# Scheduling waits in the GpSimd stream for the low-part subtractions of the two-layer graph attention kernel

A Trainium2 kernel in raw Bass, reviewed for correctness before it was run.

## The reference

~~~python
import numpy as np
import jax
import jax.numpy as jnp
def _softmax(x, axis=-1):
    return jax.nn.softmax(x, axis=axis)
def _gelu(x):
    return jax.nn.gelu(x, approximate=True)
def _silu(x):
    return jax.nn.silu(x)
def _sigmoid(x):
    return jax.nn.sigmoid(x)
def _layernorm(x, axis=-1, eps=1e-05):
    m = jnp.mean(x, axis=axis, keepdims=True)
    v = jnp.var(x, axis=axis, keepdims=True)
    return (x - m) / jnp.sqrt(v + eps)
def _scatter_add(tgt, idx, src, axis=0):
    return tgt.at[idx].add(src)
def _segment_sum(src, seg, n):
    return jax.ops.segment_sum(src, seg, n)
kernel_name = 'mk_adj_resnorm_d2_adj_r2_b2a982'
def setup_inputs(seed: int=0):
    np.random.seed(seed)
    _w = jnp.asarray
    def _rec_inputs():
        import jax
        import jax.numpy as jnp
        _gk = jax.random.key(seed)
        x = -0.0001538 + 1 * jax.random.normal(jax.random.fold_in(_gk, 1), (64, 128, 384), jnp.float32)
        _a = jax.random.bernoulli(jax.random.fold_in(_gk, 2), 0.03125, (64, 128, 128))
        _a = jnp.logical_or(_a, jnp.eye(128, dtype=bool))
        adj = _a
        return (x, adj)
    x, adj = _rec_inputs()
    def _L0_gnn_setup():
        import jax, jax.numpy as jnp
        import numpy as np
        B, S, H = (4, 1024, 384)
        NUM_HEADS = 6
        HEAD_SIZE = H // NUM_HEADS
        NEG = -9000000000000000.0
        def _heads(x):
            b, s, _ = x.shape
            return x.reshape(b, s, NUM_HEADS, HEAD_SIZE).transpose(0, 2, 1, 3)
        key = jax.random.key(seed)
        ks = jax.random.split(key, 10)
        seq_inputs = jax.random.normal(ks[0], (B, S, H), dtype=jnp.float32)
        gm = jax.random.randint(ks[1], (B, S, S), 0, 2) > 0
        graph_mask = gm | jnp.eye(S, dtype=bool)[None]
        sc = 1.0 / np.sqrt(H)
        Wq = jax.random.normal(ks[2], (H, H), dtype=jnp.float32) * sc
        bq = jnp.zeros((H,), dtype=jnp.float32)
        Wk = jax.random.normal(ks[3], (H, H), dtype=jnp.float32) * sc
        bk = jnp.zeros((H,), dtype=jnp.float32)
        Wv = jax.random.normal(ks[4], (H, H), dtype=jnp.float32) * sc
        bv = jnp.zeros((H,), dtype=jnp.float32)
        Wf = jax.random.normal(ks[5], (H, H), dtype=jnp.float32) * sc
        bf = jnp.zeros((H,), dtype=jnp.float32)
        return {'seq_inputs': seq_inputs, 'Wq': Wq, 'bq': bq, 'Wk': Wk, 'bk': bk, 'Wv': Wv, 'bv': bv, 'Wf': Wf, 'bf': bf, 'graph_mask': graph_mask}
    _L0_gnn_all = _L0_gnn_setup()
    _L0_gnn_in = {k: v for k, v in _L0_gnn_all.items() if k in ('Wq', 'bq', 'Wk', 'bk', 'Wv', 'bv', 'Wf', 'bf')}
    del _L0_gnn_all
    def _L1_gnn_setup():
        import jax, jax.numpy as jnp
        import numpy as np
        ATT_HEAD = 12
        IN_DIM = 384
        OUT_DIM = IN_DIM // ATT_HEAD
        LEAKY_ALPHA = 0.2
        B, N = (8, 256)
        key = jax.random.key(seed)
        ks = jax.random.split(key, 8)
        feat_in = jax.random.normal(ks[0], (B, N, IN_DIM), dtype=jnp.float32)
        adj = jax.random.randint(ks[1], (B, N, N), 0, 2) > 0
        lim_W = float(np.sqrt(6.0 / (IN_DIM + OUT_DIM)))
        W = jax.random.uniform(ks[2], (ATT_HEAD, IN_DIM, OUT_DIM), minval=-lim_W, maxval=lim_W, dtype=jnp.float32)
        b = jnp.zeros((OUT_DIM,), dtype=jnp.float32)
        lim_w = float(np.sqrt(6.0 / (OUT_DIM + 1)))
        w_src = jax.random.uniform(ks[3], (ATT_HEAD, OUT_DIM, 1), minval=-lim_w, maxval=lim_w, dtype=jnp.float32)
        w_dst = jax.random.uniform(ks[4], (ATT_HEAD, OUT_DIM, 1), minval=-lim_w, maxval=lim_w, dtype=jnp.float32)
        std_H = float(np.sqrt(2.0 / (IN_DIM + IN_DIM)))
        H_w = jax.random.normal(ks[5], (IN_DIM, IN_DIM), dtype=jnp.float32) * std_H
        H_b = jax.random.normal(ks[6], (IN_DIM,), dtype=jnp.float32) * 0.01
        return {'feat_in': feat_in, 'adj': adj, 'W': W, 'b': b, 'w_src': w_src, 'w_dst': w_dst, 'H_w': H_w, 'H_b': H_b}
    _L1_gnn_all = _L1_gnn_setup()
    _L1_gnn_in = {k: v for k, v in _L1_gnn_all.items() if k in ('W', 'b', 'w_src', 'w_dst', 'H_w', 'H_b')}
    del _L1_gnn_all
    return {'x': x, 'adj': adj, 'L0_gnn_Wq': _L0_gnn_in['Wq'], 'L0_gnn_bq': _L0_gnn_in['bq'], 'L0_gnn_Wk': _L0_gnn_in['Wk'], 'L0_gnn_bk': _L0_gnn_in['bk'], 'L0_gnn_Wv': _L0_gnn_in['Wv'], 'L0_gnn_bv': _L0_gnn_in['bv'], 'L0_gnn_Wf': _L0_gnn_in['Wf'], 'L0_gnn_bf': _L0_gnn_in['bf'], 'L1_gnn_W': _L1_gnn_in['W'], 'L1_gnn_b': _L1_gnn_in['b'], 'L1_gnn_w_src': _L1_gnn_in['w_src'], 'L1_gnn_w_dst': _L1_gnn_in['w_dst'], 'L1_gnn_H_w': _L1_gnn_in['H_w'], 'L1_gnn_H_b': _L1_gnn_in['H_b']}
def reference(x, adj, L0_gnn_Wq, L0_gnn_bq, L0_gnn_Wk, L0_gnn_bk, L0_gnn_Wv, L0_gnn_bv, L0_gnn_Wf, L0_gnn_bf, L1_gnn_W, L1_gnn_b, L1_gnn_w_src, L1_gnn_w_dst, L1_gnn_H_w, L1_gnn_H_b):
    import jax
    import jax.numpy as jnp
    def _L0_gnn_ref(seq_inputs, Wq, bq, Wk, bk, Wv, bv, Wf, bf, graph_mask):
        import jax, jax.numpy as jnp
        import numpy as np
        B, S, H = (4, 1024, 384)
        NUM_HEADS = 6
        HEAD_SIZE = H // NUM_HEADS
        NEG = -9000000000000000.0
        def _heads(x):
            b, s, _ = x.shape
            return x.reshape(b, s, NUM_HEADS, HEAD_SIZE).transpose(0, 2, 1, 3)
        q = _heads(seq_inputs @ Wq + bq)
        k = _heads(seq_inputs @ Wk + bk)
        v = _heads(seq_inputs @ Wv + bv)
        scores = jnp.einsum('bhqd,bhkd->bhqk', q, k) / np.sqrt(HEAD_SIZE)
        bias = jnp.where(graph_mask, 0.0, NEG)[:, None]
        probs = jax.nn.softmax(scores + bias, axis=-1)
        ctx = jnp.einsum('bhqk,bhkd->bhqd', probs, v)
        ctx = ctx.transpose(0, 2, 1, 3).reshape(seq_inputs.shape[0], seq_inputs.shape[1], H)
        return ctx @ Wf + bf
    def _L1_gnn_ref(feat_in, adj, W, b, w_src, w_dst, H_w, H_b):
        import jax, jax.numpy as jnp
        import numpy as np
        ATT_HEAD = 12
        IN_DIM = 384
        OUT_DIM = IN_DIM // ATT_HEAD
        LEAKY_ALPHA = 0.2
        B, N = (8, 256)
        h = jnp.einsum('bnd,ade->bane', feat_in, W)
        th = jnp.tanh(h)
        attn_src = jnp.einsum('bane,aeo->bano', th, w_src)
        attn_dst = jnp.einsum('bane,aeo->bano', th, w_dst)
        attn = attn_src + jnp.swapaxes(attn_dst, 2, 3)
        attn = jnp.where(attn >= 0, attn, LEAKY_ALPHA * attn)
        mask = ~adj[:, None, :, :]
        attn = jnp.where(mask, jnp.float32(-999.0), attn)
        attn = jax.nn.softmax(attn, axis=-1)
        feat_out = jnp.einsum('banm,bame->bane', attn, h) + b
        feat_out = jnp.swapaxes(feat_out, 1, 2).reshape(feat_in.shape[0], feat_in.shape[1], -1)
        feat_out = jax.nn.elu(feat_out)
        gate = jax.nn.sigmoid(feat_in @ H_w.T + H_b)
        return gate * feat_out + (1.0 - gate) * feat_in
    x = _layernorm(x + _L0_gnn_ref(x, L0_gnn_Wq, L0_gnn_bq, L0_gnn_Wk, L0_gnn_bk, L0_gnn_Wv, L0_gnn_bv, L0_gnn_Wf, L0_gnn_bf, adj), axis=-1)
    x = _layernorm(x + _L1_gnn_ref(x, adj, L1_gnn_W, L1_gnn_b, L1_gnn_w_src, L1_gnn_w_dst, L1_gnn_H_w, L1_gnn_H_b), axis=-1)
    return x
_drawn_inputs = setup_inputs
def setup_inputs(seed=0):
    import zlib
    import numpy as np
    out = dict(_drawn_inputs(seed))
    spreads = {'L0_gnn_bq': (0.0, 0.1),
     'L0_gnn_bk': (0.0, 2.0),
     'L0_gnn_bv': (0.0, 0.1),
     'L0_gnn_bf': (0.0, 0.1),
     'L1_gnn_b': (0.0, 0.1)}
    factors = {'L1_gnn_H_b': 33.06}
    for name, (base, spread) in spreads.items():
        noise = np.random.default_rng([zlib.crc32(name.encode()), seed]).standard_normal(out[name].shape)
        drawn = base * np.exp(spread * noise) if base else spread * noise
        out[name] = jnp.asarray(drawn.astype(out[name].dtype))
    for name, factor in factors.items():
        out[name] = (out[name] * factor).astype(out[name].dtype)
    return out
~~~

## The kernel before

This version passed the check below.

Parts that the change does not touch are left out, as marked.

~~~python
import math
from contextlib import ExitStack
import concourse.bass as bass
from concourse import mybir
F32 = mybir.dt.float32
F32R = mybir.dt.float32r
BF16 = mybir.dt.bfloat16
F16 = mybir.dt.float16
U8 = mybir.dt.uint8
ALU = mybir.AluOpType
ACT = mybir.ActivationFunctionType
AX = mybir.AxisListType
GRAPHS, N, D = 64, 128, 384
PAIRS = GRAPHS // 2
C = D // 128
H0 = 6
E0 = D // H0
H1 = 12
E1 = D // H1
EPS = 1e-5
SCALE0 = float(E0) ** -0.5
MASKED = 9e15
HALF_TOP = 57344.0
# ... lines 24 to 27 left out
PSCALE = 16384.0
WEIGHTS = ("Wq", "Wk", "Wv", "Wf", "W1", "Hw")
HALF_WEIGHTS = ("W1", "Hw")
DONE_BY_DMA = 16
SMALL = 4
# ... lines 33 to 85 left out
GEN_USERS = ("qk1", "qk2", "h0", "ctx1", "qk0", "h1", "pr0", "v0", "ct1", "v1", "f0", "sdt", "pr1", "pt00", "pt01", "g0", "f1", "ctx0", "pt10", "g1", "pt11", "ct0")
ZP_USERS = ("sc0", "sc1", "z0", "z1")
LATE_USERS = {"f0": 1, "h1": 1, "g0": 1, "f1": 1, "sdt": 1, "z0": 1, "ctx1": 1, "pr0": 1, "ct1": 1, "z1": 1, "g1": 1, "pr1": 1, "h0": 1}
BANKS = {"f0": 4, "h1": 2, "g0": 3, "qk0": 1, "f1": 2, "sdt": 1, "pt00": 1, "pt01": 4, "ctx0": 1, "pt10": 2, "pt11": 4, "ct0": 1, "ctx1": 2, "v0": 3, "pr0": 4, "ct1": 2, "pr1": 2, "qk1": 3, "h0": 4}
# ... lines 90 to 101 left out
def two_layer_graph_attention(nc, x, x_t, adj, weights, biases, row_biases, out):
    with ExitStack() as ctx:
        def sb(name, shape, dt=F32):
            return ctx.enter_context(nc.sbuf_tensor(name, shape, dt))
        def signal(name, stage, unit=2):
            return Signal(ctx.enter_context(nc.semaphore(name)), stage, unit)
        def pair_of(name, stage):
            sem = ctx.enter_context(nc.semaphore(name))
# ... lines 110 to 186 left out
        gen = [ctx.enter_context(nc.psum_tensor(f"gen{i}", [128, 512], F32)) for i in range(5)]
        zp = ctx.enter_context(nc.psum_tensor("zp", [128, 3, 512], F32))
# ... lines 189 to 208 left out
        passed = ctx.enter_context(nc.semaphore("passed"))
# ... lines 210 to 228 left out
        y_mom, y_var, y_rstd = pair_of("y_mom", 0), signal("y_var", 0), signal("y_rstd", 0)
        x1_ready = pair_of("x1_ready", 0)
        mask1_ready = signal("mask1_ready", 1, DONE_BY_DMA)
        mask_held = signal("mask_held", 0, DONE_BY_DMA)
# ... lines 233 to 250 left out
        f_mm, f_inv, f_norm = pair_of("f_mm", 2), pair_of("f_inv", 2), pair_of("f_norm", 2)
        f_min, f_exp = pair_of("f_min", 2), pair_of("f_exp", 2)
        f_elu, f_diff, f_gated = pair_of("f_elu", 2), pair_of("f_diff", 2), pair_of("f_gated", 2)
        y2_ready, y2_stats, y2_mom = pair_of("y2_ready", 2), pair_of("y2_stats", 2), pair_of("y2_mom", 2)
# ... lines 255 to 279 left out
        def _(sp):
# ... lines 281 to 291 left out
            def body(turn):
# ... lines 293 to 349 left out
                def hold_x1(g):
                    sp.wait_ge(x1_ready[g].sem, prev(x1_ready[g]))
                    turn.apart()
                    sp.wait_ge(x1_copied[g].sem, prev(x1_copied[g]))
# ... lines 354 to 571 left out
        def _(act):
# ... lines 573 to 588 left out
            def body(turn):
# ... lines 590 to 604 left out
                def first_high(g):
                    act.wait_ge(x1_ready[g].sem, prev(x1_ready[g]))
                    act.wait_ge(x1_turned[g].sem, prev(x1_turned[g]))
                    act.activation(x1_part[:, g, 0, :], x1[:, g, :], ACT.Copy).then_inc(x1_high[g].sem, 1)
# ... lines 609 to 680 left out
                def elu_exp(g):
                    act.wait_ge(f_min[g].sem, now(f_min[g]))
                    act.activation(f_neg[:, g, :], f_neg[:, g, :], ACT.Exp, bias=elu_top[:, :], scale=1 / X1_SCALE)\
                        .then_inc(f_exp[g].sem, 1)
# ... lines 685 to 741 left out
        def _(dve):
# ... lines 743 to 776 left out
            def body(turn):
# ... lines 778 to 924 left out
                    dve.reciprocal(ctx_rcp[:, g, :].unsqueeze(2), s[:, :, E0:]).then_inc(ctx_inv[g].sem, 1)
                def context_norm(g):
                    dve.wait_ge(ctx_inv[g].sem, now(ctx_inv[g]))
                    s = bank(f"ctx{g}")[:, 0:H0 * (E0 + 1)].rearrange("p (a e) -> p a e", a=H0)
                    dve.tensor_tensor(ctx_n[:, g, :].rearrange("p (a e) -> p a e", a=H0), s[:, :, 0:E0],
                                      ctx_rcp[:, g, :].unsqueeze(2).to_broadcast([128, H0, E0]), ALU.mult)\
                        .then_inc(ctx_ready[g].sem, 1)
                def context_low(g):
                    dve.wait_ge(ct_hi[g].sem, now(ct_hi[g]))
                    dve.wait_ge(pr_mm[g].sem, prev(pr_mm[g]))
                    dve.tensor_tensor(ctx_lo[:, g, :, :].rearrange("p c n -> p (c n)"), bank(f"ct{g}")[:, 0:D],
                                      ctx_hi[:, g, :, :].rearrange("p c n -> p (c n)").bitcast(F32), ALU.subtract)\
                        .then_inc(ct_lo[g].sem, 1)
                def add_residual(g):
                    dve.wait_ge(pr_mm[g].sem, now(pr_mm[g]))
                    dve.wait_ge(x_loaded.sem, prev(x_loaded))
                    dve.wait_ge(x1_ready[g].sem, prev(x1_ready[g]))
                    dve.tensor_tensor(y[:, g, :], bank(f"pr{g}")[:, 0:D], x_raw[:, g, :], ALU.add).then_inc(y_ready[g].sem, 1)
                def stats0(g):
                    dve.wait_ge(y_ready[g].sem, now(y_ready[g]))
                    dve.bn_stats(stats[:, g, :], y[:, g, :]).then_inc(y_stats[g].sem, 1)
                def moments0(g):
                    dve.wait_ge(y_stats[g].sem, now(y_stats[g]))
                    turn.apart()
                    dve.bn_aggr(moments[:, g, :], stats[:, g, :]).then_inc(y_mom[g].sem, 1)
                def variance0():
                    for g in range(2):
                        dve.wait_ge(y_mom[g].sem, now(y_mom[g]))
                    for g in range(2):
                        dve.wait_ge(x1_ready[g].sem, prev(x1_ready[g]))
                    dve.tensor_scalar(rstd[:, :, :], moments[:, :, 1:2], EPS, X1_SCALE ** -2, ALU.add, ALU.mult)\
                        .then_inc(y_var.sem, 2)
                def norm0(g):
                    dve.wait_ge(y_rstd.sem, now(y_rstd))
                    dve.wait_ge(x1_low[g].sem, now(x1_low[g]))
                    dve.wait_ge(x1_moved[g].sem, now(x1_moved[g]))
                    dve.tensor_scalar(x1[:, g, :], y[:, g, :], moments[:, g, 0:1], rstd[:, g, :], ALU.subtract, ALU.mult)\
                        .then_inc(x1_ready[g].sem, 1)
                def z_leak(g):
                    dve.wait_ge(z_copied[g].sem, now(z_copied[g]))
                    dve.scalar_tensor_tensor(out=z[:, g, :], in0=zp[:, :, :].rearrange("p b n -> p (b n)"), scalar=0.2,
                                             in1=z[:, g, :], op0=ALU.mult, op1=ALU.max).then_inc(z_leaky[g].sem, 1)
                def z_maxima(g):
                    dve.wait_ge(z_leaky[g].sem, now(z_leaky[g]))
                    dve.wait_ge(z_offset[g].sem, prev(z_offset[g]))
                    dve.tensor_reduce(z_max[:, g, :, 0], z[:, g, :].rearrange("p (a n) -> p a n", a=H1),
                                      AX.X, ALU.max).then_inc(z_maxed[g].sem, 1)
                def z_offsets(g):
                    dve.wait_ge(z_maxed[g].sem, now(z_maxed[g]))
                    dve.wait_ge(z_exp[g].sem, prev(z_exp[g]))
                    dve.tensor_reduce(z_off[:, g, :], z_max[:, g, :, :], AX.X, ALU.add, negate=True)\
                        .then_inc(z_offset[g].sem, 1)
                def features_inverse(g):
                    dve.wait_ge(f_mm[g].sem, now(f_mm[g]))
                    s = bank(f"f{g}")[:, 0:H1 * (E1 + 1)].rearrange("p (a e) -> p a e", a=H1)
                    dve.reciprocal(f_rcp[:, g, :].unsqueeze(2), s[:, :, E1:]).then_inc(f_inv[g].sem, 1)
                def features_norm(g):
                    dve.wait_ge(f_inv[g].sem, now(f_inv[g]))
                    s = bank(f"f{g}")[:, 0:H1 * (E1 + 1)].rearrange("p (a e) -> p a e", a=H1)
                    dve.wait_ge(y2_ready[g].sem, prev(y2_ready[g]))
                    dve.scalar_tensor_tensor(out=f[:, g, :].rearrange("p (a e) -> p a e", a=H1), in0=s[:, :, 0:E1],
                                             scalar=f_unit[:, :],
                                             in1=f_rcp[:, g, :].unsqueeze(2).to_broadcast([128, H1, E1]),
                                             op0=ALU.mult, op1=ALU.mult).then_inc(f_norm[g].sem, 1)
                def features_negative(g):
                    dve.wait_ge(f_norm[g].sem, now(f_norm[g]))
                    dve.wait_ge(f_elu[g].sem, prev(f_elu[g]))
                    dve.tensor_scalar(f_neg[:, g, :], f[:, g, :], 0.0, None, ALU.min).then_inc(f_min[g].sem, 1)
                def elu(g):
                    dve.wait_ge(f_exp[g].sem, now(f_exp[g]))
                    dve.scalar_tensor_tensor(out=f[:, g, :], in0=f_neg[:, g, :], scalar=-X1_SCALE, in1=f[:, g, :],
                                             op0=ALU.add, op1=ALU.max).then_inc(f_elu[g].sem, 1)
                def stats1(g):
                    dve.wait_ge(y2_ready[g].sem, now(y2_ready[g]))
                    dve.bn_stats(stats2[:, g, :], y2[:, g, :]).then_inc(y2_stats[g].sem, 1)
                def moments1(g):
                    dve.wait_ge(y2_stats[g].sem, now(y2_stats[g]))
                    turn.apart()
                    dve.bn_aggr(moments2[:, g, :], stats2[:, g, :]).then_inc(y2_mom[g].sem, 1)
                def variance1():
                    for g in range(2):
                        dve.wait_ge(y2_mom[g].sem, now(y2_mom[g]))
                    for g in range(2):
                        dve.wait_ge(out_ready[g].sem, prev(out_ready[g]))
                    dve.tensor_scalar(rstd2[:, :, :], moments2[:, :, 1:2], EPS / 4 * X1_SCALE ** 2, None, ALU.add)\
                        .then_inc(y2_var.sem, 2)
                def shift_norm1(g):
                    dve.wait_ge(y2_rstd.sem, now(y2_rstd))
                    dve.wait_ge(out_ready[g].sem, prev(out_ready[g]))
                    dve.tensor_scalar(shift1[:, g, :], moments2[:, g, 0:1], rstd2[:, g, :], -1.0, ALU.mult, ALU.mult)\
                        .then_inc(norm1_shift[g].sem, 1)
                turn.later(1, z_maxima, 1)
                turn.late(0, context_inverse, 1)
                turn.later(1, z_offsets, 1)
                turn.late(0, context_norm, 1)
                turn.late(1, hidden_raised, 0)
                turn.step(0, queries_keys, 1)
                turn.step(0, weight_top, "W1")
                turn.step(0, weight_top, "Hw")
                turn.step(0, queries_keys, 2)
                turn.step(0, queries_keys, 0)
                turn.step(0, later_weight, "Wf")
                turn.late(1, source_target_sums, 0)
                turn.late(1, hidden_raised, 1)
                turn.late(0, add_residual, 0)
                turn.late(0, stats0, 0)
                turn.late(1, source_target_sums, 1)
                turn.late(1, source_target_part1)
                turn.late(1, source_target_residue)
                turn.late(1, source_target_part2)
                turn.late(1, source_target_part3)
                turn.step(0, scores_masked, 0)
                turn.late(0, context_low, 1)
                turn.step(0, scores_max, 0)
                turn.late(2, features_inverse, 0)
                turn.late(2, features_norm, 0)
                turn.late(2, features_negative, 0)
                turn.step(0, value_residue, 0)
                turn.step(0, scores_masked, 1)
                turn.late(0, moments0, 0)
                turn.step(0, scores_max, 1)
                turn.step(0, biases_and_unit)
                turn.late(0, add_residual, 1)
                turn.late(2, elu, 0)
                turn.late(0, stats0, 1)
                turn.step(0, weights0_low, 0, 0)
                turn.late(0, moments0, 1)
                turn.step(0, weights0_low, 0, 1)
                turn.late(2, features_inverse, 1)
                turn.late(2, features_norm, 1)
                turn.late(0, variance0)
                turn.late(2, features_negative, 1)
                turn.step(0, value_residue, 1)
                turn.late(0, norm0, 0)
                turn.step(0, context_inverse, 0)
                turn.late(2, elu, 1)
                turn.step(0, context_norm, 0)
                turn.step(0, later_weight, "W1")
                turn.step(0, later_weight, "Hw")
                turn.step(0, gate_biases)
                turn.late(1, z_leak, 0)
                turn.late(0, norm0, 1)
                turn.late(1, z_maxima, 0)
                turn.step(0, weights0_low, 1, 0)
                turn.late(1, z_offsets, 0)
                turn.late(2, stats1, 0)
                turn.step(0, weights0_low, 1, 1)
                turn.late(2, stats1, 1)
                turn.late(2, moments1, 0)
                turn.late(2, moments1, 1)
                turn.late(2, variance1)
                turn.late(1, z_leak, 1)
                turn.late(2, shift_norm1, 0)
                turn.late(2, shift_norm1, 1)
                turn.step(0, context_low, 0)
            turns(dve, passed, body, first_biases)
        @block.gpsimd
        def _(pool):
            pool.memset(ident[:, :], 1.0).then_inc(ones_ready.sem, 1)
            pool.memset(ident_bf[:, :], 1.0).then_inc(ones_ready.sem, 1)
            pool.wait_ge(ones_ready.sem, 2)
            for tile in (ident, ident_bf):
                pool.affine_select(out=tile[:, :], in_=tile[:, :], compare_op=ALU.is_equal, fill=0.0, base=0,
                                   pattern=[[-1, 128]], channel_multiplier=1).then_inc(consts_ready.sem, 1)
            pool.memset(row_head[:, :], 0.0).then_inc(heads_ready.sem, 1)
            for part in range(3):
                pool.wait_ge(heads_ready.sem, 1 + part)
                pool.affine_select(out=row_head[:, :], in_=row_head[:, :], compare_op=ALU.not_equal, fill=1.0,
                                   base=-H1 * part, pattern=[[-1, H1]], channel_multiplier=1)\
                    .then_inc(heads_ready.sem, 1)
            pool.memset(rstd[:, :, :], 1.0).then_inc(consts_ready.sem, 1)
            pool.wait_ge(fills_ready.sem, 1)
            def biases_loaded():
                pool.wait_ge(small_loaded.sem, 16 * SMALL)
            def body(turn):
                now, prev = turn.now, turn.prev
                def mask0_bias():
                    pool.wait_ge(adj0_loaded.sem, prev(adj0_loaded))
                    pool.wait_ge(sc_masked[1].sem, prev(sc_masked[1]))
                    pool.wait_ge(mask_held.sem, prev(mask_held))
                    turn.apart()
                    pool.tensor_scalar(mask0[:, :, :], adj0[:, :, :], -1.0, MASKED, ALU.add, ALU.mult)\
                        .then_inc(mask0_ready.sem, 2)
                def source_target_products(g):
                    pool.wait_ge(h_tanh[g].sem, now(h_tanh[g]))
                    pool.wait_ge(sd_sum[g].sem, prev(sd_sum[g]))
                    pool.tensor_tensor(prod[:, g, :].rearrange("p (s d) -> p s d", s=2),
                                       th[:, g:g + 1, :].to_broadcast([128, 2, D]),
                                       rows["w_sd"][:, :].rearrange("p (s d) -> p s d", s=2), ALU.mult)\
                        .then_inc(sd_prod[g].sem, 1)
                def hidden_low(g):
                    pool.wait_ge(h_done[0][g].sem, now(h_done[0][g]))
                    pool.wait_ge(f_mm[g].sem, now(f_mm[g]))
                    pool.tensor_tensor(h_part[1][:, g, :, 0:E1], h_res[:, g, :].rearrange("p (a e) -> p a e", a=H1),
                                       h_part[0][:, g, :, 0:E1], ALU.subtract).then_inc(h_done[1][g].sem, 1)
                def value_part3(g):
                    pool.wait_ge(v_done[1][g].sem, now(v_done[1][g]))
                    pool.tensor_tensor(v_part[2][:, g, :, 0:E0], v_res[:, g, :].rearrange("p (a e) -> p a e", a=H0),
                                       v_part[1][:, g, :, 0:E0], ALU.subtract).then_inc(v_done[2][g].sem, 1)
                def next_x_low():
                    pool.wait_ge(xt_hi_made.sem, now(xt_hi_made))
                    pool.tensor_tensor(xt_lo[:, :, :].rearrange("p c n -> p (c n)"),
                                       xt_raw[:, :, :].rearrange("p c n -> p (c n)"),
                                       xt_hi[:, :, :].rearrange("p c n -> p (c n)").bitcast(F32), ALU.subtract)\
                        .then_inc(xt_split.sem, 2)
                def first_low(g):
                    pool.wait_ge(x1_high[g].sem, now(x1_high[g]))
                    pool.wait_ge(x1_turned[g].sem, prev(x1_turned[g]))
                    pool.tensor_tensor(x1_part[:, g, 1, :], x1[:, g, :], x1_part[:, g, 0, :], ALU.subtract)\
                        .then_inc(x1_low[g].sem, 1)
                def deviation0():
                    pool.wait_ge(y_var.sem, now(y_var))
                    pool.tensor_tensor(rstd[:, :, 0], rstd[:, :, 0], half_neg[:, :].to_broadcast([128, 2]), ALU.pow)\
                        .then_inc(y_rstd.sem, 2)
                def deviation1():
                    pool.wait_ge(y2_var.sem, now(y2_var))
                    pool.tensor_tensor(rstd2[:, :, 0], rstd2[:, :, 0], half_neg[:, :].to_broadcast([128, 2]), ALU.pow)\
                        .then_inc(y2_rstd.sem, 2)
                def weights1_low(g):
                    pool.wait_ge(w1_hi[g].sem, now(w1_hi[g]))
                    pool.wait_ge(wt_turned[g].sem, prev(wt_turned[g]))
                    pool.tensor_tensor(p1_lo[:, g, :], z[:, g, :], p1_hi[:, g, :], ALU.subtract).then_inc(w1_lo[g].sem, 1)
                def features_difference(g):
                    pool.wait_ge(f_elu[g].sem, now(f_elu[g]))
                    pool.wait_ge(x1_copied[g].sem, prev(x1_copied[g]))
                    pool.tensor_tensor(f[:, g, :], f[:, g, :], x1_kept[:, g, :], ALU.subtract).then_inc(f_diff[g].sem, 1)
                def gated_features(g):
                    pool.wait_ge(f_diff[g].sem, now(f_diff[g]))
                    pool.wait_ge(g_plus[g].sem, prev(g_plus[g]))
                    pool.tensor_tensor(f[:, g, :], f[:, g, :], gate[:, g, :], ALU.mult).then_inc(f_gated[g].sem, 1)
                def mix(g):
                    pool.wait_ge(f_gated[g].sem, now(f_gated[g]))
                    pool.wait_ge(x1_copied[g].sem, prev(x1_copied[g]))
                    pool.wait_ge(out_ready[g].sem, prev(out_ready[g]))
                    pool.tensor_tensor(y2[:, g, :], f[:, g, :], x1_kept[:, g, :], ALU.add).then_inc(y2_ready[g].sem, 1)
                turn.later(1, hidden_low, 1)
                turn.late(1, source_target_products, 0)
                turn.later(1, weights1_low, 0)
                turn.late(1, source_target_products, 1)
                turn.step(0, mask0_bias)
                turn.later(1, weights1_low, 1)
                turn.step(-1, next_x_low)
                turn.step(0, value_part3, 0)
                turn.late(2, features_difference, 0)
                turn.late(2, gated_features, 0)
                turn.late(0, deviation0)
                turn.late(2, features_difference, 1)
                turn.late(2, gated_features, 1)
                turn.step(1, first_low, 0)
                turn.late(2, mix, 0)
                turn.late(2, mix, 1)
                turn.step(1, first_low, 1)
                turn.step(0, value_part3, 1)
                turn.late(2, deviation1)
                turn.late(1, hidden_low, 0)
            turns(pool, passed, body, biases_loaded)
def kernel(x, adj, L0_gnn_Wq, L0_gnn_bq, L0_gnn_Wk, L0_gnn_bk, L0_gnn_Wv, L0_gnn_bv, L0_gnn_Wf, L0_gnn_bf,
           L1_gnn_W, L1_gnn_b, L1_gnn_w_src, L1_gnn_w_dst, L1_gnn_H_w, L1_gnn_H_b):
    import numpy as np
    import concourse.bacc as bacc
    from concourse.bass_utils import run_bass_kernel_spmd
    nc = bacc.Bacc("TRN2", target_bir_lowering=False, num_devices=1)
    arrays = {}
    def given(name, a):
        a = np.ascontiguousarray(a)
        arrays[name] = a
        return nc.dram_tensor(name, a.shape, mybir.dt.from_np(a.dtype), kind="ExternalInput").ap()
    def chunked(a):
        return np.asarray(a).reshape(C, 128, D).transpose(1, 0, 2).reshape(128, C * D)
    x, adj = np.asarray(x), np.asarray(adj)
    x_d = given("x", x)
    x_t = given("x_t", x.reshape(PAIRS, 2 * N, C, 128).transpose(0, 3, 2, 1))
    adj_d = given("adj", adj)
    weights = {
        "Wq": given("Wq", chunked(L0_gnn_Wq)),
        "Wk": given("Wk", chunked(L0_gnn_Wk)),
        "Wv": given("Wv", chunked(L0_gnn_Wv)),
        "Wf": given("Wf", chunked(L0_gnn_Wf)),
        "W1": given("W1", chunked(np.asarray(L1_gnn_W).transpose(1, 0, 2).reshape(D, D))),
        "Hw": given("Hw", chunked(np.asarray(L1_gnn_H_w).T)),
    }
    biases = {
        "bq": given("bq", np.asarray(L0_gnn_bq).reshape(C, 128).T),
        "bk": given("bk", np.asarray(L0_gnn_bk).reshape(C, 128).T),
        "bv": given("bv", np.asarray(L0_gnn_bv).reshape(C, 128).T),
    }
    w_sd = np.concatenate([np.asarray(L1_gnn_w_src).reshape(D), np.asarray(L1_gnn_w_dst).reshape(D)])
    row_biases = {"bf": given("bf", L0_gnn_bf), "b1": given("b1", L1_gnn_b),
                  "Hb": given("Hb", L1_gnn_H_b), "w_sd": given("w_sd", w_sd)}
    out = nc.dram_tensor("out", (GRAPHS, N, D), F32, kind="ExternalOutput").ap()
    two_layer_graph_attention(nc, x_d, x_t, adj_d, weights, biases, row_biases, out)
    r = run_bass_kernel_spmd(nc, [arrays], core_ids=[0])
    return r.results[0]["out"]
~~~

## The change

The change moves two GpSimd subtractions to later points of a turn without changing what they compute. `next_x_low` is held until the Vector engine has made the negative part of the second layer's features. `first_low` is held until the second graph's first normalisation is finished. Both keep two-input GpSimd reads of SBUF away from Vector work that is on the critical path, since the two engines share an SBUF port pair.

~~~diff
--- before.py
+++ after.py
@@ -1121,14 +1121,16 @@
                     pool.wait_ge(v_done[1][g].sem, now(v_done[1][g]))
                     pool.tensor_tensor(v_part[2][:, g, :, 0:E0], v_res[:, g, :].rearrange("p (a e) -> p a e", a=H0),
                                        v_part[1][:, g, :, 0:E0], ALU.subtract).then_inc(v_done[2][g].sem, 1)
                 def next_x_low():
+                    pool.wait_ge(f_min[0].sem, prev(f_min[0]))
                     pool.wait_ge(xt_hi_made.sem, now(xt_hi_made))
                     pool.tensor_tensor(xt_lo[:, :, :].rearrange("p c n -> p (c n)"),
                                        xt_raw[:, :, :].rearrange("p c n -> p (c n)"),
                                        xt_hi[:, :, :].rearrange("p c n -> p (c n)").bitcast(F32), ALU.subtract)\
                         .then_inc(xt_split.sem, 2)
                 def first_low(g):
+                    pool.wait_ge(x1_ready[1].sem, now(x1_ready[1]))
                     pool.wait_ge(x1_high[g].sem, now(x1_high[g]))
                     pool.wait_ge(x1_turned[g].sem, prev(x1_turned[g]))
                     pool.tensor_tensor(x1_part[:, g, 1, :], x1[:, g, :], x1_part[:, g, 0, :], ALU.subtract)\
                         .then_inc(x1_low[g].sem, 1)
~~~

## The check

The check is the build for the chip, then a run in the instruction-level simulator with its race detector on. The run must end, and the outputs must be finite and agree with the reference within bounds. The ways it can end:

A. it passes
B. a data race: two accesses to the same memory (SBUF, PSUM or DRAM) that nothing orders, a PSUM bank conflict among them
C. a semaphore race: a wait that different increments can meet, or an increment or clear that is not ordered with a wait and can change what the wait sees
D. deadlock or hang: instructions wait on each other for ever, whether the build finds the cycle, the simulator stops, or the run times out
E. NaN or inf turns up in an output or on the way
F. wrong values: finite, but they differ from the reference by more than the check allows
G. a read of memory that was never written or still holds another tile's data, or an access out of bounds
H. the build refuses the kernel: no space, an operand or instruction that the hardware rules do not allow, or a check of the builder such as low-precision accumulation
I. the chip stops the program with an error

## The review, before the run

The diff adds two waits. It moves no data, changes no shape or operand, and adds no increment. Existing orderings can only become stricter, so the main question is whether each awaited increment can happen before the waiting instruction.

**How `now` and `prev` count.** The class is not shown, but its users fix the meaning. `first_high` reads `x1` and guards that read with `prev(x1_ready[g])`, and `hold_x1` uses the same value. `x1_ready` has stage 0 and these readers work one stage behind. In logical turn T, `prev(x1_ready)` therefore covers pair T-1, and `now(x1_ready)` covers pair T.

`hidden_low` with `now(f_mm[g])` and `gated_features` with `prev(g_plus[g])` fit this reading. `late` runs the same logical turn one body later: `context_inverse` for graph 1 stands before `queries_keys` of the new pair.

**Wait in `next_x_low`.** `prev(f_min[0])` from a stage -1 step names logical turn T-1. The Vector engine runs that turn's `features_negative(0)` as `late(2)` in the same body.
- It needs `f_mm`, which needs `weights1_low`. Both calls of that stand earlier in the GpSimd list.
- The Vector steps ahead of it include `scores_masked(0)`, which needs `mask0`. `mask0_bias` also stands earlier in the GpSimd list.
- Its `prev` waits, `prev(f_elu[g])` and, inside `features_norm`, `prev(y2_ready[g])`, reach back to an earlier body.

No cycle shows in this code. The Tensor engine's order is not visible, and early turns rely on non-positive targets being trivial, as other cross-stage waits do.

**Wait in `first_low`.** This place deserves the least trust. The line is `pool.wait_ge(x1_ready[1].sem, now(x1_ready[1]))`.
- `first_low` in logical turn T reads `x1` of pair T-1. Data readiness is already covered: `now(x1_high[g])` follows `first_high`, which waited for `prev(x1_ready[g])`.
- The new target is one unit higher, so it names `norm0(1)` of pair T.
- `norm0(g)` of pair T overwrites the same `x1[:, g, :]`, which has one buffer. It protects the earlier reader with `dve.wait_ge(x1_low[g].sem, now(x1_low[g]))`, and that increment comes from `first_low(g)` of logical turn T.

`first_low` and `first_high` do use the same logical turn. Both wait `prev(x1_turned[g])` before writing `x1_part` of one pair.

In numbers, with two units per turn, take T = 1. `first_low(0)` for pair 0 waits for `x1_ready` to reach 4. Pair 0's two `norm0` calls bring it to 2. Pair 1's `norm0(0)` waits for `x1_low` from `first_low(0)` of pair 0, and its `norm0(1)` waits for `first_low(1)`.

`first_low(1)` stands behind `first_low(0)` in the in-order GpSimd stream. GpSimd waits for the Vector engine and the Vector engine waits for GpSimd, so `x1_ready` stays at 2. If late work were instead counted in the turn where it runs, the two `now` waits would still face each other.

The matching target for "second graph normalised in this body" would be `prev(x1_ready[1])`, the form the other new wait uses. No path around the cycle is visible: `first_low` is the only writer of `x1_low`, and `norm0` the only writer of `x1_ready`.

**Checked and safe.**
- Data races: no ordering edge is removed and no access is added.
- Semaphore counts: the increments are unchanged, and both awaited semaphores are written only by the Vector engine, in order.
- Operands: both subtractions keep their SBUF operands, so GpSimd touches no PSUM.
- Numerics: unchanged in any run that gets through.
- Build rules: a wait on an existing semaphore is legal on GpSimd.

The remaining doubt is the hidden definition of `now` and `prev`, but the passing `x1` hazards leave little room for another meaning.

Chances: A 6%, B 1%, C 2%, D 88%, E 0.5%, F 1%, G 0.5%, H 0.5%, I 0.5%.

Forecast: D

## The result

The version deadlocked.

~~~text
DeadlockException: Deadlock detected!
simulate(): machine quiescent with 7 timeline(s) still parked — deadlock:
  core 0 I-1009: parked on SemWait { wait: SyncWait { sync_type: semaphore, id: 187, ant_name: Some("x1_turned0"), wait_mode: sem_ge_imm, wait_value: Some(16), wait_reg: None }, receive_overhead_ns: 12 }
  core 0 I-3510: parked on SemWait { wait: SyncWait { sync_type: semaphore, id: 189, ant_name: Some("h_mm"), wait_mode: sem_ge_imm, wait_value: Some(1), wait_reg: None }, receive_overhead_ns: 4 }
  core 0 I-4661: parked on SemWait { wait: SyncWait { sync_type: semaphore, id: 166, ant_name: Some("ctx_mm"), wait_mode: sem_ge_imm, wait_value: Some(4), wait_reg: None }, receive_overhead_ns: 7 }
  core 0 I-4663: parked on DeviceAcquire { device: Engine { engine: DVE, component: WAIT_STAGE }, role: OTHER, parts: DeviceParts { mask: 65535, mode: 0 } }
  core 0 I-4666: parked on DeviceAcquire { device: Engine { engine: DVE, component: WAIT_STAGE }, role: OTHER, parts: DeviceParts { mask: 65535, mode: 0 } }
  core 0 I-5761: parked on SemWait { wait: SyncWait { sync_type: semaphore, id: 178, ant_name: Some("x1_ready"), wait_mode: sem_ge_imm, wait_value: Some(4), wait_reg: None }, receive_overhead_ns: 8 }
  core 0 I-86: parked on SemWait { wait: SyncWait { sync_type: semaphore, id: 186, ant_name: Some("x1_low"), wait_mode: sem_ge_imm, wait_value: Some(1), wait_reg: None }, receive_overhead_ns: 0 }
  Core 0: PE waits for SP, SP waits for PL, PL waits for DVE, DVE waits for PE.
  The program has branches, so an instruction said to be still to come may never run.
  Core 0: PE is stuck at I-1009 (EventSemaphore, just before kernel.py:393): x1_turned0 (Sem187) is 0 and must be >= 16. SP I-87 (DmaTransposeAnt, kernel.py:325) would add 16, but comes 1 instruction after I-86, where SP is stuck; 6 more instructions would add to it.
  Core 0: SP is stuck at I-86 (EventSemaphore, just before kernel.py:325): x1_low (Sem186) is 0 and must be >= 1. PL I-5762 (TensorTensor, kernel.py:1135) would add 1, but comes 1 instruction after I-5761, where PL is stuck; 13 more instructions would add to it.
  Core 0: PL is stuck at I-5761 (EventSemaphore, just before kernel.py:1135): x1_ready (Sem178) is 2 and must be >= 4. DVE I-4753 (TensorScalarPtr, kernel.py:961) would add 1, but comes 58 instructions after I-4661, where DVE is stuck; 11 more instructions would add to it.
[cut]
~~~

## The repair

A later version passed the same check. Against the failing version:

~~~diff
--- before.py
+++ after.py
@@ -1123,19 +1123,19 @@
                                        v_part[1][:, g, :, 0:E0], ALU.subtract).then_inc(v_done[2][g].sem, 1)
                 def next_x_low():
                     pool.wait_ge(f_min[0].sem, prev(f_min[0]))
                     pool.wait_ge(xt_hi_made.sem, now(xt_hi_made))
                     pool.tensor_tensor(xt_lo[:, :, :].rearrange("p c n -> p (c n)"),
                                        xt_raw[:, :, :].rearrange("p c n -> p (c n)"),
                                        xt_hi[:, :, :].rearrange("p c n -> p (c n)").bitcast(F32), ALU.subtract)\
                         .then_inc(xt_split.sem, 2)
                 def first_low(g):
-                    pool.wait_ge(x1_ready[1].sem, now(x1_ready[1]))
+                    pool.wait_ge(x1_ready[1].sem, prev(x1_ready[1]))
                     pool.wait_ge(x1_high[g].sem, now(x1_high[g]))
                     pool.wait_ge(x1_turned[g].sem, prev(x1_turned[g]))
                     pool.tensor_tensor(x1_part[:, g, 1, :], x1[:, g, :], x1_part[:, g, 0, :], ALU.subtract)\
                         .then_inc(x1_low[g].sem, 1)
                 def deviation0():
                     pool.wait_ge(y_var.sem, now(y_var))
                     pool.tensor_tensor(rstd[:, :, 0], rstd[:, :, 0], half_neg[:, :].to_broadcast([128, 2]), ALU.pow)\
                         .then_inc(y_rstd.sem, 2)
                 def deviation1():
~~~

## Why

**The fault** is one added line in `first_low`:

`pool.wait_ge(x1_ready[1].sem, now(x1_ready[1]))`

`first_low` works one stage behind `norm0`, the writer of `x1`. Its partner `first_high` shows this: before reading the same `x1[:, g, :]` it waits on `prev(x1_ready[g])`. For this stage, `prev` names the pair whose `x1` is being split, and `now` names the following pair.

**The arithmetic.** Each pair brings two increments of `x1_ready`, one from each `norm0` call. The message lists that semaphore as `x1_ready`, at 2, with 4 demanded. `x1_low` is still 0, so no `first_low` has run, and the stuck one is the first, which serves the first pair. The 2 is that pair's two `norm0` calls, so its data is ready. The 4 needs both `norm0` calls of the second pair.

**Code order on each engine, waiter before holder:**
- PL: the wait I-5761 stands one instruction before I-5762, the subtraction that adds the first unit to `x1_low`.
- SP: the wait I-86 (`x1_low` at least 1) stands one instruction before I-87, a DMA transpose that adds 16 to `x1_turned0`.
- PE: it is stuck at I-1009, waiting for `x1_turned0` to reach 16.
- DVE: the wait I-4661 (`ctx_mm` at least 4) stands 58 instructions before I-4753, the next instruction that would add to `x1_ready`.

PL will not split the first pair until the second pair is normalised. Without the low part SP does not start that transpose, and without the transpose PE does not proceed. DVE waits for PE at `ctx_mm` and never comes to the second pair's `norm0`. The tool states this loop as "PE waits for SP, SP waits for PL, PL waits for DVE, DVE waits for PE."

A further obstacle lies later in the DVE stream. `norm0` overwrites the single `x1` buffer and first waits on `now(x1_low[g])`. Had DVE come as far as that line, it would have been held there too, if it names the first pair's low part, as protecting the buffer requires. Waits ahead of it may also have held DVE: `norm0` waits on `y_rstd` before it, and that comes from `deviation0` in the blocked GpSimd stream. The run did not get that far.

**The repair** changes one word, `now` to `prev`, on that line. The target becomes the same pair's second `norm0`. By the unit of two that is 2, the value `x1_ready` already held when the failing run stopped. PL then passes the new wait, and the loop loses its PL-to-DVE edge.

This cures the fault: `first_low` still waits until both graphs of its own pair are normalised, and nothing asks it to wait for a later overwrite of the buffer it is reading. The later version passed the same check.

The other added line, `pool.wait_ge(f_min[0].sem, prev(f_min[0]))` in `next_x_low`, is kept unchanged by the repair and is not among the waits that the tool names, so it is not the cause of the failure.

**Not settled:** the definitions of `now` and `prev` are left out, so their meaning rests on their users and on the message. The message is cut before the DVE entry, so the PE instruction that would raise `ctx_mm` is not shown. I-3510, parked on `h_mm`, is outside the loop that the tool names. Whether the repaired wait improves timing is not shown.

## On a chip

It would hang on a chip too, because the engines run independent streams joined only by semaphores, and none of these waits can be met while the others hold. The Trainium skill's page "Debugging Trainium Hangs" lists an unsatisfiable set of semaphore waits as a usual cause of kernel hangs, which end in an execution timeout. The loop itself rests on the code and the tool message; no chip run is shown.

## The review in hindsight

The review was right. The deciding step was to count the stage: `first_high` guards the same read with `prev(x1_ready[g])`, so `now` had to name the next pair. The figures it gave, "waits for `x1_ready` to reach 4" with the semaphore staying at 2, are those of the tool. The replacement it suggested, `prev(x1_ready[1])`, is the repair. It also cleared the wait in `next_x_low`, which the passing version keeps.

One detail differs. The review closed the loop directly, with `norm0` on the Vector engine waiting for `x1_low`. In the run the Vector engine stopped 58 instructions before its next `norm0`, at `ctx_mm`, and the loop closed through the transpose on SP and through PE. The step the review described is at most a further obstacle, one that the run never reached. Its letter does not depend on this, since the blocked GpSimd wait is the same in both loops.

## What to carry to other kernels

In a software-pipelined kernel, a wait added for scheduling needs its turn worked out as carefully as one added for data: find an existing wait on the same semaphore in work of the same stage and compare `now` with `prev`. Then ask whether the awaited instruction overwrites a buffer that the waiting instruction still reads. If it does, the writer must already wait for this reader, and the new wait points backwards. Follow the consequence through every consumer of the blocked instruction, because the loop may close earlier through other engines, as it did here through a DMA transpose and the Tensor engine.
